# A change to a kernel

A Trainium2 kernel in raw Bass. Each change is traced through the code before it is run; then its result is given, and at the end why.

## The inputs

From the reference program:

~~~python
kernel_name = 'mk_conv_preact_d2_conv_nchw128_r2_6216d5'
~~~

The reference program's inputs, by name, type and shape:

~~~text
x: float32 [2, 64, 128, 128]
L0_conv_e0b0c1: float32 [64, 64, 3, 3]
L0_conv_e0b0c2: float32 [64, 64, 3, 3]
L0_conv_e0b1c1: float32 [64, 64, 3, 3]
L0_conv_e0b1c2: float32 [64, 64, 3, 3]
L0_conv_e1b0c1: float32 [64, 64, 3, 3]
L0_conv_e1b0c2: float32 [64, 64, 3, 3]
L0_conv_e1b0ds: float32 [64, 64, 1, 1]
L0_conv_e1b1c1: float32 [64, 64, 3, 3]
L0_conv_e1b1c2: float32 [64, 64, 3, 3]
L0_conv_e2b0c1: float32 [64, 64, 3, 3]
L0_conv_e2b0c2: float32 [64, 64, 3, 3]
L0_conv_e2b0ds: float32 [64, 64, 1, 1]
L0_conv_e2b1c1: float32 [64, 64, 3, 3]
L0_conv_e2b1c2: float32 [64, 64, 3, 3]
L0_conv_dec0w: float32 [64, 64, 2, 2]
L0_conv_dec1w: float32 [64, 64, 2, 2]
L1_conv_w_off: float32 [18, 64, 3, 3]
L1_conv_b_off: float32 [18]
L1_conv_w_def: float32 [64, 64, 3, 3]
~~~

## The kernel

This version passes the check below. Parts that the changes do not touch are left out, as marked.

~~~python
from contextlib import ExitStack
import numpy as np
import concourse.bass as bass
from concourse import mybir
F32 = mybir.dt.float32
BF16 = mybir.dt.bfloat16
I32 = mybir.dt.int32
ACT = mybir.ActivationFunctionType
ALU = mybir.AluOpType
AX = mybir.AxisListType
P = 128
BN_S = float(1.0 / np.sqrt(1.0 + 0.001))
IMAGES, CH, H0, W0 = 2, 64, 128, 128
BANK = 512
RING = 4
GN_EPS = 1e-5
BLOCKS = 4
K = 3
TAPS = K * K
PS = 4
# ... lines 21 to 23 left out
PHASES = PS
QUADS = W0 // PHASES + 2
SLOTS = 4
# ... lines 27 to 32 left out
WINDOWS = PATCHES // 2 + 1
OFFC = 2 * TAPS
PARTS = 3
# ... lines 36 to 38 left out
HALF_W = W0 // 2
OFF_STRIP = PARTS * 2 * PS * HALF_W
# ... lines 41 to 49 stand in the diff
EDGE_PITCH = W0 + 2
GROUP_BLOCKS = [(0, 3), (3, 6), (6, 9), (9, 12), (12, 14), (14, 16)]
# ... lines 52 to 58 left out
COLS = 12
# ... lines 60 to 66 left out
class Level:
    def __init__(self, side, step):
        self.side = side
        self.rows = side // BLOCKS
        self.step = step
        self.steps = self.rows // self.step
        self.cols = self.step * side
# ... lines 74 to 90 stand in the diff
PE_AT, PE_TILES = {}, 0
for _n, _t in LAYERS:
# ... lines 93 to 104 stand in the diff
LAYER_OF = [(name, t) for name, tiles in LAYERS for t in range(tiles)]
def loop(eng, start, end):
    if end - start == 1:
        yield start
# ... lines 109 to 115 stand in the diff
        at = 0
        def place(name, shape, dt, offset):
            return nc.alloc_sbuf_tensor_at(name, shape, dt, offset=offset)
# ... lines 119 to 123 left out
        class Map:
            def __init__(self, start):
                self.at = start
            def __call__(self, name, shape, dt=F32):
                t = place(name, shape, dt, self.at)
                self.at += size(shape, dt)
                assert self.at <= LIMIT, (name, self.at)
                return t
# ... lines 132 to 137 left out
        flag = m("flag", [1, 1], I32)
        maps_start = m.at
# ... lines 140 to 162 stand in the diff
        stats = m("stats", [P, 16, 6])
# ... lines 164 to 170 stand in the diff
        offs = m2("offs", [P, 2, IMAGES, OFF_COLS], BF16)
        win = m2("win", [P, 2, IMAGES, WINDOWS, CH])
# ... lines 173 to 178 left out
        m3 = Map(maps_start)
# ... lines 180 to 184 left out
        g_rows = m3("g_rows", [P, YSTEP, CH])
        g_hat_x = m3("g_hat_x", [P, BANK])
# ... lines 187 to 193 stand in the diff
        psum = E(nc.psum_tensor("psum", [P, 8, BANK], F32))
# ... lines 195 to 201 stand in the diff
        raw_in = [sem(f"raw_in{q}") for q in range(2)]
        x1_out = sem("x1_out")
        pe_tiles = sem("pe_tiles")
        act_tiles = sem("act_tiles")
        dve_tiles = sem("dve_tiles")
        dve_step = sem("dve_step")
# ... lines 208 to 213 left out
        rows_free = sem("rows_free")
        freed = sem("freed")
# ... lines 216 to 221 stand in the diff
        pm_out = [sem(f"pm_out{i}") for i in range(SLOTS)]
        off_ready = sem("off_ready")
        pool_step = sem("pool_step")
        off_split = sem("off_split")
        parts_out = [sem(f"parts_out{i}") for i in range(SLOTS)]
# ... lines 227 to 251 left out
        zeros_set = sem("zeros_set")
# ... lines 253 to 270 left out
        MARGIN, ONE = 16, 1
        ONE_SEMS = [final_rows, raw_added, g_hats, g_conv, g_sampled, g_abs, g_sum, g_taken]
        x1d = nc.dram_tensor("x1d", [IMAGES, CH, H0, W0], F32, kind="Internal").ap()
        pixd = nc.dram_tensor("pixd", [IMAGES, PADH, PHASES, QUADS, CH], F32, kind="Internal").ap()
        offd = nc.dram_tensor("offd", [IMAGES, ODD_AT, STRIPS + 2, PARTS * 2 * PS * HALF_W], BF16, kind="Internal").ap()
        RELU, IDENT = ACT.Relu, ACT.Identity
# ... lines 277 to 280 left out
        def band(t, level, slot, step):
            r0 = 1 + level.step * step
            return t[:, slot, r0:r0 + level.step, 1:1 + level.side]
        def eight_rows(t, n):
            r0 = 1 + 8 * (n % 2)
# ... lines 286 to 291 stand in the diff
                for row, quad in ((0, 0), (HALO + H0, QUADS - 1)):
                    above = pixd[b, row:row + HALO].rearrange("r s q c -> (r s q c)").rearrange("(p f) -> p f", p=P)
                    eng.dma_start(above, zeros[:, 0:above.shape[1]]).then_inc(MARGIN_SEMS[n], MARGIN)
# ... lines 295 to 300 left out
        def settled(eng):
            eng.sem_inc(carried, 1)
# ... lines 303 to 328 left out
        def _(sp):
            def load_x(b, q):
# ... lines 331 to 333 left out
                for loc in range(2):
                    r0 = 32 * (2 * (q // 2) + loc) + 16 * (q % 2)
                    src = x[bass.ds(b, 1), :, r0:r0 + 16, :].rearrange("b c r w -> (b c) r w")
                    sp.dma_start(quarter(X, q)[CH * loc:CH * loc + CH], src).then_inc(x_in[q], 16)
            def raw_rows(b, q):
                if q >= 2:
                    sp.wait_ge(raw_added, ONE + (b * 4 + q - 1))
# ... lines 341 to 348 stand in the diff
                    sp.dma_start(raw[CH * loc:CH * loc + CH, q % 2], src).then_inc(raw_in[q % 2], 16)
            def store_parts(b, n):
                sp.wait_ge(off_split, b * 8 + (n + 1 + SLOTS))
                batch, loc = divmod(n, 2)
                first = 1 + 8 * (2 * (batch // 2) + loc) + 4 * (batch % 2)
# ... lines 354 to 409 left out
            def sampling_constants():
                sp.wait_ge(rows_free, 4 * IMAGES + 4)
                sp.wait_ge(x1_out, MARGIN + IMAGES * 8 * 16)
                sp.dma_start(sels[:], sel).then_inc(sel_in, 16)
                for slot in range(2):
# ... lines 415 to 421 stand in the diff
                    x1_rows(b, q)
# ... lines 423 to 451 left out
            for counted in ONE_SEMS:
                sp.sem_inc(counted, ONE)
            sp.dma_start(gmats[:], gmat).then_inc(c_in, 16)
            sp.dma_start(idents[:], ident).then_inc(c_in, 16)
            sp.dma_start(boffs[:], boff).then_inc(c_in, 16)
# ... lines 457 to 466 stand in the diff
                image(b, next_x)
            image(IMAGES - 1, next_stage)
            sp.wait_ge(x1_out, MARGIN + (IMAGES * 8 * 16))
            for i in range(SLOTS):
                sp.wait_ge(pm_out[i], MARGIN + (IMAGES * 2 * 64))
# ... lines 472 to 542 left out
        def _(pe):
            def evicted(b, layer, tiles):
                if layer in ACT_AT:
                    pe.wait_ge(act_tiles, b * ACT_TILES + (RING + ACT_AT[layer] + tiles))
                else:
                    pe.wait_ge(dve_tiles, b * DVE_TILES + (DVE_AT[layer] + tiles))
                settled(pe)
            def bank_free(b, at):
# ... lines 551 to 553 left out
                else:
                    layer, t = LAYER_OF[at - RING]
                    evicted(b, layer, t + 1)
            def rows_in(src, level, stride, loc, slot, step, tap):
# ... lines 558 to 567 stand in the diff
                    for tap in range(TAPS):
                        for rg in range(2):
                            for cg in range(2):
                                slot = cg
                                o = psum[CH * cg:CH * cg + CH, (at + rg) % RING, 0:level.cols]
                                mm = pe.matmul(by_rows(o, level), w3s[CH * rg:CH * rg + CH, W_AT[layer], tap, :],
                                               rows_in(src, level, stride, rg, slot, step, tap), start=tap == 0,
                                               stop=tap == TAPS - 1, skip_group_check=True)
                            if tap == TAPS - 1:
                                mm.then_inc(pe_tiles, 1)
            def shortcut(b, layer, src, level, which, prev):
                if level is QUART:
                    evicted(b, prev, TILES_OF[prev])
                    bank_free(b, PE_AT[layer])
                    o = bank(PE_AT[layer] % RING).rearrange("p (s r w) -> p s r w", s=2, w=level.side)
                    rows = src[:, :, 1:1 + 2 * level.rows:2, 1:1 + 2 * level.side:2]
                    pe.matmul(o, wdss[:, which, :], rows, start=True, stop=True).then_inc(pe_tiles, 1)
# ... lines 585 to 591 stand in the diff
                    rows = src[:, t // 2, r0:r0 + 16:2, 1:1 + 2 * level.side:2]
                    pe.matmul(by_rows(bank(at % RING), level), wdss[:, which, :], rows, start=True,
                              stop=True).then_inc(pe_tiles, 1)
# ... lines 595 to 633 left out
            def turns(b, n):
                pe.wait_ge(turn_taken, b * 16 + (n + 1))
                settled(pe)
                pe.wait_ge(turn_ready, b * 16 + (n + 1))
                settled(pe)
                to = psum[:, TURN_BANK + n % 2, :].rearrange("p (l e c) -> p e l c", l=2, c=CH)
# ... lines 640 to 658 stand in the diff
                conv3(b, "e2b0c1", HX, HALF, QUART, "e1b1c2", 2)
                shortcut(b, "e2ds", HX, QUART, 1, "e1b1c2")
                conv3(b, "e2b0c2", QT, QUART, QUART, "e2b0c1")
                conv3(b, "e2b1c1", QX, QUART, QUART, "e2b0c2")
                conv3(b, "e2b1c2", QT, QUART, QUART, "e2b1c1")
# ... lines 664 to 669 stand in the diff
                    turns(b, 4 * batch + 3)
            def distances(s, r, slot, count, n):
                j, ky = r % 2, n // K
# ... lines 673 to 864 left out
        def _(act):
            def relu_rows(b, layer, dst, level):
                for pos, step in enumerate(ORDER[layer]):
                    for slot in range(2):
                        at = PE_AT[layer] + 2 * pos + slot
                        act.wait_ge(pe_tiles, b * PE_TILES + (at + 1))
                        src = by_rows(psum[:, at % RING, 0:level.cols], level)
                        ins = act.activation(band(dst, level, slot, step), src, RELU, scale=BN_S)
                        inner = slice(1, 1 + level.side)
                        if step == 0:
                            to, of = (slice(0, P), slice(0, P)) if slot else (slice(0, CH), slice(CH, P))
                            ins = act.activation(dst[to, 1 - slot, level.rows + 1, inner], src[of, 0, :], RELU, scale=BN_S)
                        if step == level.steps - 1:
                            to, of = (slice(CH, P), slice(0, CH)) if slot else (slice(0, P), slice(0, P))
                            ins = act.activation(dst[to, 1 - slot, 0, inner], src[of, level.step - 1, :], RELU, scale=BN_S)
                        ins.then_inc(act_tiles, 1)
# ... lines 881 to 923 left out
                act.wait_ge(act_tiles, b * ACT_TILES + (RING + ACT_AT["off"] + n + 1))
# ... lines 925 to 927 left out
            def take_turned(b, n):
                use, slot = n // 2, n // 2 % SLOTS
                if n % 2 == 0:
# ... lines 931 to 953 stand in the diff
                for batch in range(5):
# ... lines 955 to 1038 left out
            def g_unit(b, t, opar, u):
                with act.Fori(0, TAPS) as k:
                    tap = u * TAPS + k
                    act.wait_ge(g_dist, tap + 1)
                    act.wait_ge(g_hats, ONE + (tap * CHUNKS))
                    act.activation(g_hat_x[:], psum[:, 0, :], ACT.Abs).then_inc(g_abs, 1)
                    act.activation(g_y[:], psum[:, 1, :], ACT.Copy).then_inc(g_abs, 1)
            general(act, g_unit)
# ... lines 1047 to 1056 stand in the diff
            S_AT["gn2"], STEPS = STEPS, STEPS + 7
            S_AT["norm2"], STEPS = STEPS, STEPS + 4
            def halos(t, level, slot, step):
                inner, end = slice(1, 1 + level.side), level.rows + 1
                if step == 0 and slot == 0:
                    ins = dve.tensor_copy(t[0:CH, 0, end, inner], t[CH:P, 0, 1, inner])
                if step == 0 and slot == 1:
                    dve.tensor_copy(t[0:CH, 1, end, inner], t[CH:P, 1, 1, inner])
                    ins = dve.tensor_copy(t[CH:P, 0, end, inner], t[0:CH, 1, 1, inner])
                if step == level.steps - 1 and slot == 0:
                    dve.tensor_copy(t[CH:P, 0, 0, inner], t[0:CH, 0, level.rows, inner])
                    ins = dve.tensor_copy(t[0:CH, 1, 0, inner], t[CH:P, 0, level.rows, inner])
                if step == level.steps - 1 and slot == 1:
                    ins = dve.tensor_copy(t[CH:P, 1, 0, inner], t[0:CH, 1, level.rows, inner])
                return ins
# ... lines 1072 to 1094 left out
            def group_stats(b, j, s0):
# ... lines 1096 to 1112 left out
                dve.scalar_tensor_tensor(out=gn[:, 8:9], in0=gn[:, 7:8], scalar=gn[:, 7:8], in1=gn[:, 5:6], op0=ALU.mult,
                                         op1=ALU.mult).then_inc(dve_step, 1)
                step(5)
                dve.tensor_scalar(gn[:, 8:9], gn[:, 8:9], -0.5, 1.5, ALU.mult, ALU.add).then_inc(dve_step, 1)
                step(6)
# ... lines 1118 to 1134 stand in the diff
                for e in range(RUN):
                    dst = tp[:, n, P * e:P * e + P].rearrange("p (r f i) -> p r f i", r=4, f=PHASES)
                    ins = dve.tensor_scalar(dst, src[:, e], gn[:, 2:3], gn[:, 9:10], ALU.subtract, ALU.mult)
                ins.then_inc(turn_ready, 1)
# ... lines 1139 to 1167 left out
                dve.wait_ge(pe_tiles, b * PE_TILES + PE_AT["e1b0c2"])
# ... lines 1169 to 1176 left out
            def dec1_rows(b):
                dve.wait_ge(raw_added, ONE + (4 * b + 4))
                settled(dve)
                for n in range(4):
                    for u in range(4):
                        k, l = divmod(u, 2)
                        dve.wait_ge(act_tiles, b * ACT_TILES + (RING + ACT_AT["dec1"] + 4 * n + u + 1))
                        r0 = 1 + 16 * (n % 2) + k
                        rows = X[:, n // 2, r0:r0 + 15:2, 1 + l:1 + W0:2]
                        dve.tensor_tensor(rows, by_rows(tmp[:, u, :], HALF), rows, ALU.add).then_inc(dve_tiles, 1)
                    dve.wait_ge(dve_tiles, b * DVE_TILES + (DVE_AT["dec1"] + 4 * n + 4))
# ... lines 1188 to 1199 stand in the diff
                    for c in range(4):
                        ins = dve.bn_stats(stats[:, 4 * q + c, :], band(X, FULL, q // 2, 4 * (q % 2) + c))
                ins.then_inc(stats_in, 1)
# ... lines 1203 to 1211 stand in the diff
                add_relu_rows(b, "e2b0c2", QX, QUART)
# ... lines 1213 to 1340 left out
        def _(pool):
# ... lines 1342 to 1348 stand in the diff
                    def step(k):
                        pool.wait_ge(pool_step, b * 24 + (3 * n + k))
                        settled(pool)
                    pool.tensor_tensor(offr[:, u, :], off32[:, slot, :], offp[:, slot, 0, :], ALU.subtract).then_inc(pool_step, 1)
# ... lines 1353 to 1355 left out
                    pool.tensor_tensor(offp[:, slot, 2, :], offr[:, u, :], offp[:, slot, 1, :], ALU.subtract).then_inc(pool_step, 1)
                    step(3)
                    pool.nop().then_inc(off_split, 1)
            pool.wait_ge(strip_sum, STRIPS + 1)
# ... lines 1360 to 1367 stand in the diff
    wx = np.concatenate([np.tile(PHASES * (quad - 1) + HALO + phase + np.arange(n), WIN) for quad, phase, n in WIN_PARTS])
    for k in range(TAPS):
        ky, kx = divmod(k, K)
# ... lines 1371 to 1381 left out
    rows = PS * (QUAD + 2)
    r = np.zeros((P - CONST_AT, rows, HALF_W), np.float32)
    r[0] = 1.0
    for ky in range(K):
# ... lines 1386 to 1389 left out
        for kx in range(K):
# ... lines 1391 to 1397 left out
        ky, kx = divmod(k, K)
# ... lines 1399 to 1409 left out
    rows = 8 * np.arange(TILES8)[:, None, None] + 4 * np.arange(2)[None, :, None] + np.arange(4)[None, None, :]
    r[:, :, 1] = rows[..., None]
    return r.reshape(TILES8, 2, 3, BANK).astype(np.dtype("bfloat16"))
def kernel(**inputs):
# ... lines 1414 to 1416 left out
    by_in = lambda name: np.transpose(inputs[L0 + name], (1, 2, 3, 0))
    boff = np.zeros((P, 2), np.float32)
    boff[:, 1] = -(REACH - 2.0 ** -6)
    for at in range(0, P, ODD_AT):
        boff[at:at + OFFC, 0] = inputs[L1 + "b_off"]
# ... lines 1422 to 1427 stand in the diff
        for which in range(2):
            wds[half, which, half] = by_in(("e1b0ds", "e2b0ds")[which])[:, 0, 0]
            wdec[half, which, :, half] = np.transpose(inputs[L0 + ("dec0w", "dec1w")[which]], (0, 2, 3, 1)).reshape(CH, 4, CH)
    woff = np.zeros((CH, TAPS, ODD_AT), np.float32)
    woff[:, :, 0:OFFC] = np.transpose(inputs[L1 + "w_off"], (1, 2, 3, 0)).reshape(CH, TAPS, OFFC)
    wdef = np.transpose(inputs[L1 + "w_def"], (1, 2, 3, 0)).reshape(CH, TAPS, CH)
# ... lines 1434 to 1439 stand in the diff
        "woff": np.concatenate([woff, woff], 0),
        "boff": boff,
# ... lines 1442 to 1457 left out
~~~

## The check

Each version is built for the chip and then run in the instruction-level simulator with its race detector on. The run must end, and the outputs must be finite and agree with the reference within bounds. A version can fail by a data race, a semaphore race, a deadlock, NaN or inf, wrong values, a read of memory that it has not written, or a refusal by the build. The simulator fills memory that was never written with NaN and refuses most reads of bytes that still belong to an earlier tile.

## Change 1, to the kernel above

~~~diff
--- before.py
+++ after.py
@@ -41,9 +41,26 @@
 QUAD = 4
 OFF_COLS = (QUAD + 2) * PS * HALF_W
 ODD_AT = 32
-CONV3 = ["e0b0c1", "e0b0c2", "e0b1c1", "e0b1c2", "e1b0c1", "e1b0c2", "e1b1c1", "e1b1c2", "e2b0c1", "e2b0c2", "e2b1c1",
-         "e2b1c2"]
+PAIRED = ["e0b0c1", "e0b0c2", "e0b1c1", "e0b1c2"]
+CONV3 = ["e1b0c1", "e1b0c2", "e1b1c1", "e1b1c2", "e2b0c1", "e2b0c2", "e2b1c1", "e2b1c2"]
 W_AT = {name: n for n, name in enumerate(CONV3)}
+TERMS = 4
+V1, V2, V3, V4 = range(TERMS)
+CHUNK = 8
+PARTS_OF = 4
+STEPS_OF = PARTS_OF * len(PAIRED)
+PAIR_W = W0 // 2
+V_ROWS = H0 // BLOCKS + 2
+V_HIGH = 25
+V_AT = [V_HIGH, 0, V_HIGH, 0]
+CHUNKS_OF = [[0, 1, 2, 3], [1, 2, 3, 0], [2, 1, 0, 3], [1, 2, 3, 0]]
+MADE_IN = [[0, 1, 2, 3]] + CHUNKS_OF[:3]
+def chunks_needed(i, chunk, ky):
+    chunks = [chunk] + ([chunk - 1] if ky == 0 and chunk > 0 else []) + ([chunk + 1] if ky == 2 and chunk < PARTS_OF - 1 else [])
+    return max(MADE_IN[i].index(c) + 1 for c in chunks)
+def rows_by_need(i, chunk):
+    edge = lambda ky: (ky == 0 and chunk == 0 and i > 0) or (ky == 2 and chunk == PARTS_OF - 1)
+    return sorted(range(K), key=lambda ky: (edge(ky), chunks_needed(i, chunk, ky), ky != 1))
 UNITS = TAPS
 DIST_RING = 6
 TAP_PITCH = BANK + 2
@@ -74,17 +91,15 @@
 FULL, HALF, QUART = Level(H0, 4), Level(H0 // 2, 4), Level(H0 // 4, 8)
 def turned_from(first, steps):
     return [(first + n) % steps for n in range(steps)]
-ORDER = {"norm1": turned_from(7, 8), "e0b0c1": turned_from(0, 8), "e0b0c2": turned_from(1, 8), "e0b1c1": turned_from(2, 8), "e0b1c2": turned_from(3, 8),
-         "e1b0c1": turned_from(2, 4), "e1b0c2": turned_from(3, 4),
+ORDER = {"e1b0c1": turned_from(2, 4), "e1b0c2": turned_from(3, 4),
          "e1b1c1": turned_from(0, 4), "e1b1c2": turned_from(1, 4), "e2b0c1": [0], "e2b0c2": [0], "e2b1c1": [0],
          "e2b1c2": [0]}
 def tiles_needed(prev, prev_level, step, level, stride):
     lo, hi = level.step * step * stride - 1, (level.step * (step + 1) - 1) * stride + 1
     rows = [r % prev_level.rows for r in range(lo, hi + 1) if stride == 1 or r < prev_level.rows]
     return 2 * max(ORDER[prev].index(r // prev_level.step) + 1 for r in rows)
-NORM1 = [(slot, step) for step in ORDER["norm1"] for slot in range(2)]
 NORM2 = [(0, step) for step in (7, 0, 1, 2, 3, 4, 5, 6)] + [(1, step) for step in (0, 7, 1, 2, 3, 4, 5, 6)]
-LAYERS = [("e0b0c1", 16), ("e0b0c2", 16), ("e0b1c1", 16), ("e0b1c2", 16), ("e1b0c1", 8), ("e1ds", 4), ("e1b0c2", 8),
+LAYERS = [("e1b0c1", 8), ("e1ds", 4), ("e1b0c2", 8),
           ("e1b1c1", 8), ("e1b1c2", 8), ("e2b0c1", 2), ("e2ds", 1), ("e2b0c2", 2), ("e2b1c1", 2), ("e2b1c2", 2), ("dec0", 4),
           ("dec1", 16), ("off", 8)]
 TILES_OF = dict(LAYERS)
@@ -93,12 +108,12 @@
     PE_AT[_n] = PE_TILES
     PE_TILES += _t
 DVE_AT, DVE_TILES = {}, 0
-for _n, _t in [("norm1", 16), ("e0b0c2", 16), ("e0b1c2", 16), ("e1b0c2", 8), ("e1b1c2", 8), ("e2b0c2", 2), ("e2b1c2", 2),
+for _n, _t in [("e1b0c2", 8), ("e1b1c2", 8), ("e2b0c2", 2), ("e2b1c2", 2),
                ("dec0", 4), ("dec1", 16), ("norm2", 16)]:
     DVE_AT[_n] = DVE_TILES
     DVE_TILES += _t
 ACT_AT, ACT_TILES = {}, 0
-for _n, _t in [("e0b0c1", 16), ("e0b1c1", 16), ("e1b0c1", 8), ("e1ds", 4), ("e1b1c1", 8), ("e2b0c1", 2), ("e2ds", 1),
+for _n, _t in [("e1b0c1", 8), ("e1ds", 4), ("e1b1c1", 8), ("e2b0c1", 2), ("e2ds", 1),
                ("e2b1c1", 2), ("dec0", 4), ("dec1", 16), ("off", 8)]:
     ACT_AT[_n] = ACT_TILES
     ACT_TILES += _t
@@ -109,7 +124,7 @@
     elif end > start:
         with eng.Fori(start, end) as i:
             yield i
-def build(nc, x, w3, wds, wdec, woff, boff, wdef, wtaps, gmat, ident, sel, rampc, selg, places, out):
+def build(nc, x, w4, w3, wds, wdec, woff, boff, wdef, wtaps, gmat, ident, sel, rampc, selg, places, out):
     es = ExitStack()
     with es:
         E = es.enter_context
@@ -140,23 +155,8 @@
         def block_map(name, level):
             return m(name, [P, 2, level.rows + 2, level.side + 2])
         X = block_map("xm", FULL)
-        HX, HT = block_map("hxm", HALF), block_map("htm", HALF)
-        QX, QT = block_map("qxm", QUART), block_map("qtm", QUART)
-        T = block_map("tm", FULL)
-        w3s = m("w3s", [P, len(CONV3), TAPS, CH])
-        wdss = m("wdss", [P, 2, P])
-        wdecs = m("wdecs", [P, 2, 4, P])
+        u4 = m("u4", [P, len(PAIRED), TERMS, K, CH])
         woffs = m("woffs", [P, TAPS, ODD_AT])
-        split = Map(m.at)
-        raw = m("raw", [P, 2, 16, 128])
-        turn = Map(m.at)
-        tmp = m("tmp", [P, 4, BANK])
-        turned = turn("turned", [P, SLOTS, 2, BANK])
-        m.at = turn.at
-        offp = split("offp", [P, SLOTS, PARTS, BANK], BF16)
-        offr = split("offr", [P, 2, BANK])
-        off32 = m("off32", [P, SLOTS, BANK])
-        offa = m("offa", [P, BANK])
         boffs = m("boffs", [P, 2])
         gmats = m("gmats", [P, 128])
         idents = m("idents", [P, 128])
@@ -164,7 +164,31 @@
         mv = m("mv", [P, 2])
         gn = m("gn", [P, 12])
         zeros = m("zeros", [P, 256])
-        tp = m("tp", [P, 16, BANK])
+        zeros_b = m("zeros_b", [P, OFF_STRIP], BF16)
+        turned = Map(m.at)("turned", [P, SLOTS, 2, BANK])
+        stage = m("stage", [P, 2, 2, CHUNK, W0 + 2])
+        tmp = Map(m.at)("tmp", [P, 4, BANK])
+        mid = m("mid", [P, 2, 2, BANK])
+        V_ROW = 4 * 2 * TERMS * PAIR_W
+        low, turn, mids, high = Map(m.at), Map(m.at + V_HIGH * V_ROW), Map(m.at + V_HIGH * V_ROW), Map(m.at + V_ROWS * V_ROW)
+        V = m("v", [P, V_HIGH + V_ROWS, 2, TERMS, PAIR_W])
+        w4s = place("w4s", [P, len(PAIRED), TAPS, CH], F32, low.at)
+        offp = low("offp", [P, SLOTS, PARTS, BANK], BF16)
+        off32 = low("off32", [P, SLOTS, BANK])
+        offr = low("offr", [P, 2, BANK])
+        offa = low("offa", [P, BANK])
+        assert low.at <= turn.at
+        def half_map(name, level):
+            return high(name, [P, 2, level.rows + 2, level.side + 2])
+        HX, HT = half_map("hxm", HALF), half_map("htm", HALF)
+        QX, QT = half_map("qxm", QUART), half_map("qtm", QUART)
+        w3s = high("w3s", [P, len(CONV3), TAPS, CH])
+        wdss = high("wdss", [P, 2, P])
+        wdecs = high("wdecs", [P, 2, 4, P])
+        raw = mids("raw", [P, 2, 16, 128])
+        T = turn("tm", [P, 2, FULL.rows + 2, FULL.side + 2])
+        tp = turn("tp", [P, 16, BANK])
+        assert max(high.at, turn.at) <= m.at
         m2 = Map(maps_start)
         sels = m2("sels", [P, 2 * TAPS, P], BF16)
         wdefs = m2("wdefs", [P, TAPS, CH])
@@ -187,7 +211,6 @@
         g_y = m3("g_y", [P, BANK])
         g_t = m3("g_t", [P, YSTEP, BANK])
         g_hat = m3("g_hat", [P, YSTEP, BANK])
-        zeros_b = m("zeros_b", [P, OFF_STRIP], BF16)
         g_val = m3("g_val", [CH, BANK])
         g_x1 = m3("g_x1", [CH, BANK])
         g_out = m3("g_out", [CH, BANK])
@@ -195,7 +218,6 @@
         TURN_BANK, STAT_BANK = RING, RING + 2
         def sem(name):
             return E(nc.semaphore(name))
-        w_first = sem("w_first")
         w_in = sem("w_in")
         c_in = sem("c_in")
         x_in = [sem(f"x_in{q}") for q in range(4)]
@@ -216,6 +238,29 @@
         raw_added = sem("raw_added")
         final_rows = sem("final_rows")
         borders = sem("borders")
+        half_borders = sem("half_borders")
+        turn_borders = sem("turn_borders")
+        cleared = sem("cleared")
+        w4_in = sem("w4_in")
+        u_step = sem("u_step")
+        u_made = sem("u_made")
+        gn_ready = sem("gn_ready")
+        normed = sem("normed")
+        last_row = sem("last_row")
+        v_made = [sem(f"v{v + 1}_made") for v in range(TERMS)]
+        halo_top = sem("halo_top")
+        halo_bottom = sem("halo_bottom")
+        m2_made = sem("m2_made")
+        m3_made = sem("m3_made")
+        m2_copied = sem("m2_copied")
+        minus_made = sem("minus_made")
+        plus_made = sem("plus_made")
+        odd_made = sem("odd_made")
+        even_made = sem("even_made")
+        odd_taken = sem("odd_taken")
+        even_taken = sem("even_taken")
+        x_relu = sem("x_relu")
+        x_halo = sem("x_halo")
         turn_ready = sem("turn_ready")
         turn_done = sem("turn_done")
         turn_taken = sem("turn_taken")
@@ -286,6 +331,22 @@
             return t[:, n // 2, r0:r0 + 8, 1:1 + HALF.side]
         def quarter(t, n):
             return t[:, n // 2, 1 + 16 * (n % 2):17 + 16 * (n % 2), 1:129]
+        def v_rows(i, row, n):
+            return V[:, V_AT[i] + 1 + row:V_AT[i] + 1 + row + n]
+        def term(rows, v):
+            at, sign = ((0, 2), (1, 2), (2, 1), (1, 3))[v], (-1, 1, -1, -1)[v]
+            a, b = (rows[:, :, :, c:c + 2 * PAIR_W - 1:2] for c in at)
+            return a, b, ALU.add if sign > 0 else ALU.subtract
+        def pair_banks(n, odd):
+            first = 4 * (n % 2) + (0 if odd else 2)
+            return psum[:, first:first + 2, :]
+        def pair_rows(n, odd):
+            return pair_banks(n, odd).rearrange("p s (r j) -> p s r j", j=PAIR_W)
+        def every_other(rows, odd):
+            return rows[:, :, :, 1 + odd:1 + odd + 2 * PAIR_W - 1:2]
+        def x_chunk(chunk, first=0, n=CHUNK):
+            r0 = 1 + CHUNK * chunk + first
+            return X[:, :, r0:r0 + n, :]
         def margins(eng):
             n = 0
             for b in range(IMAGES):
@@ -341,8 +402,7 @@
                 else:
                     sp.wait_ge(raw_added, ONE + (b * 4))
                     settled(sp)
-                    for s in range(SLOTS):
-                        sp.wait_ge(parts_out[s], MARGIN + (b * 32))
+                    sp.wait_ge(even_made, b * STEPS_OF + STEPS_OF)
                 for loc in range(2):
                     r0 = 32 * (2 * (q // 2) + loc) + 16 * (q % 2)
                     src = x[bass.ds(b, 1), :, r0:r0 + 16, :].rearrange("b c r w -> (b c) r w")
@@ -415,7 +475,14 @@
                     for b in range(IMAGES):
                         sp.dma_start(offs[CONST_AT:P, slot, b], rampc).then_inc(sel_in, 16)
                 sp.dma_start(wdefs[:], wtaps).then_inc(sel_in, 16)
+            def weights(b):
+                sp.wait_ge(even_made, b * STEPS_OF + 3 * PARTS_OF)
+                for lo, hi in W_CHUNKS:
+                    sp.dma_start(w3s[:, lo:hi], w3[:, lo:hi]).then_inc(w_in, 16)
+                for dst, src in ((wdss, wds), (wdecs, wdec)):
+                    sp.dma_start(dst[:], src).then_inc(w_in, 16)
             def image(b, then):
+                weights(b)
                 for q in range(4):
                     raw_rows(b, q)
                 for q in range(4):
@@ -457,10 +524,7 @@
             sp.sem_inc(rows_free, 4)
             for q in range(4):
                 load_x(0, q)
-            for lo, hi in W_CHUNKS:
-                sp.dma_start(w3s[:, lo:hi], w3[:, lo:hi]).then_inc(w_in, 16)
-            for dst, src in ((wdss, wds), (wdecs, wdec), (woffs, woff)):
-                sp.dma_start(dst[:], src).then_inc(w_in, 16)
+            sp.dma_start(woffs[:], woff).then_inc(c_in, 16)
             sp.wait_ge(zeros_set, 1)
             margins(sp)
             for b in loop(sp, 0, IMAGES - 1):
@@ -558,10 +622,70 @@
                 ky, kx = divmod(tap, K)
                 r0, rows, side = level.step * step * stride + ky, level.step * stride, level.side * stride
                 return src[CH * loc:CH * loc + CH, slot, r0:r0 + rows:stride, kx:kx + side:stride]
+            def term_rows(b, i, chunk, v, ky):
+                pe.wait_ge(v_made[v], b * STEPS_OF + (PARTS_OF * i + chunks_needed(i, chunk, ky)))
+                if ky == 0 and chunk == 0:
+                    pe.wait_ge(halo_top, b * len(PAIRED) + (i + 1))
+                if ky == K - 1 and chunk == PARTS_OF - 1:
+                    pe.wait_ge(halo_bottom, b * len(PAIRED) + (i + 1))
+                settled(pe)
+            def products(i, n, chunk, v, ky, odd, start, stop):
+                at = V_AT[i] + CHUNK * chunk + ky
+                for rg in range(2):
+                    for cg in range(2):
+                        half = slice(CH * rg, CH * rg + CH)
+                        o = pair_banks(n, odd)[CH * cg:CH * cg + CH, rg].rearrange("p (r j) -> p r j", j=PAIR_W)
+                        mm = pe.matmul(o, u4[half, i, v, ky, :], V[half, at:at + CHUNK, cg, v, :], start=start, stop=stop,
+                                       skip_group_check=True)
+                return mm
+            def inner(b, i, p):
+                n, chunk = PARTS_OF * i + p, CHUNKS_OF[i][p]
+                kys = rows_by_need(i, chunk)
+                for few in (kys[:2], kys[2:]):
+                    for v, odd, taken, made in ((V2, True, odd_taken, m2_made), (V3, False, even_taken, m3_made)):
+                        for ky in few:
+                            if ky == kys[0]:
+                                pe.wait_ge(taken, b * STEPS_OF + (n + 1))
+                            term_rows(b, i, chunk, v, ky)
+                            mm = products(i, n, chunk, v, ky, odd, ky == kys[0], ky == kys[2])
+                        if ky == kys[2]:
+                            mm.then_inc(made, 1)
+            def outer(b, i, p):
+                n, chunk = PARTS_OF * i + p, CHUNKS_OF[i][p]
+                kys = rows_by_need(i, chunk)
+                for v, odd, seed, made in ((V4, True, minus_made, odd_made), (V1, False, plus_made, even_made)):
+                    pe.wait_ge(seed, b * STEPS_OF + (n + 1))
+                    for ky in kys:
+                        term_rows(b, i, chunk, v, ky)
+                        mm = products(i, n, chunk, v, ky, odd, False, ky == kys[2])
+                    mm.then_inc(made, 1)
+            def paired(b, i):
+                inner(b, i, 0)
+                inner(b, i, 1)
+                outer(b, i, 0)
+                for p in range(2, PARTS_OF):
+                    inner(b, i, p)
+                    outer(b, i, p - 1)
+                outer(b, i, PARTS_OF - 1)
+            def x_made(b, step):
+                if step is None:
+                    pe.wait_ge(x_relu, b * (2 * PARTS_OF) + 2 * PARTS_OF)
+                    settled(pe)
+                    return
+                chunks = [step, step - 1] if step else [0]
+                pe.wait_ge(x_relu, b * (2 * PARTS_OF) + (PARTS_OF + max(CHUNKS_OF[3].index(c) + 1 for c in chunks)))
+                if step == 0:
+                    pe.wait_ge(x_halo, b + 1)
+                settled(pe)
             def conv3(b, layer, src, src_level, level, prev, stride=1):
                 for pos, step in enumerate(ORDER[layer]):
                     at = PE_AT[layer] + 2 * pos
-                    evicted(b, prev, tiles_needed(prev, src_level, step, level, stride))
+                    if prev is None:
+                        x_made(b, step)
+                        pe.wait_ge(odd_taken, b * STEPS_OF + (STEPS_OF + 1))
+                        pe.wait_ge(even_taken, b * STEPS_OF + (STEPS_OF + 1))
+                    else:
+                        evicted(b, prev, tiles_needed(prev, src_level, step, level, stride))
                     bank_free(b, at + 1)
                     if layer in DVE_AT and at + 1 - RING >= 0 and LAYER_OF[at + 1 - RING][0] != LAYER_OF[at - RING][0]:
                         bank_free(b, at)
@@ -585,7 +709,7 @@
                     return
                 for t in range(4):
                     if t == 0:
-                        evicted(b, prev, TILES_OF[prev])
+                        x_made(b, None)
                     at = PE_AT[layer] + t
                     bank_free(b, at)
                     r0 = 1 + 16 * (t % 2)
@@ -640,19 +764,19 @@
                 for e in range(RUN):
                     mm = pe.transpose(to[:, e], tp[:, n, P * e:P * e + P], idents[:])
                 mm.then_inc(turn_done, 1)
-            pe.wait_ge(c_in, 3 * 16)
+            pe.wait_ge(c_in, 4 * 16)
             with pe.Fori(0, IMAGES) as b:
                 group_sums(2 * b)
-                pe.wait_ge(w_first, 16)
+                pe.wait_ge(u_made, 1)
+                pe.wait_ge(turn_taken, b * 16 + 2)
+                pe.wait_ge(act_tiles, b * ACT_TILES + RING)
                 settled(pe)
-                conv3(b, "e0b0c1", X, FULL, FULL, "norm1")
-                pe.wait_ge(w_in, W_DMAS * 16)
+                for i in range(len(PAIRED)):
+                    paired(b, i)
+                pe.wait_ge(w_in, b * (W_DMAS * 16) + W_DMAS * 16)
                 settled(pe)
-                conv3(b, "e0b0c2", T, FULL, FULL, "e0b0c1")
-                conv3(b, "e0b1c1", X, FULL, FULL, "e0b0c2")
-                conv3(b, "e0b1c2", T, FULL, FULL, "e0b1c1")
-                conv3(b, "e1b0c1", X, FULL, HALF, "e0b1c2", 2)
-                shortcut(b, "e1ds", X, HALF, 0, "e0b1c2")
+                conv3(b, "e1b0c1", X, FULL, HALF, None, 2)
+                shortcut(b, "e1ds", X, HALF, 0, None)
                 conv3(b, "e1b0c2", HT, HALF, HALF, "e1b0c1")
                 conv3(b, "e1b1c1", HX, HALF, HALF, "e1b0c2")
                 conv3(b, "e1b1c2", HT, HALF, HALF, "e1b1c1")
@@ -664,6 +788,7 @@
                 deconv0(b)
                 deconv1(b)
                 group_sums(2 * b + 1)
+                pe.wait_ge(turn_borders, b + 1)
                 for batch in range(4):
                     offsets(b, batch)
                     turns(b, 4 * batch + 2)
@@ -931,23 +1056,93 @@
                     act.wait_ge(pm_out[slot], MARGIN + (b * 128 + 64 * (use // SLOTS)))
                 act.wait_ge(turn_done, b * 16 + (n + 1))
                 act.activation(turned[:, slot, n % 2, :], psum[:, TURN_BANK + n % 2, :], ACT.Copy).then_inc(turn_taken, 1)
-            act.dma_start(w3s[:, 0], w3[:, 0]).then_inc(w_first, 16)
+            def copy_m2(b, n):
+                act.wait_ge(m2_made, b * STEPS_OF + (n + 1))
+                act.activation(mid[:, n % 2], pair_banks(n, True), ACT.Copy).then_inc(m2_copied, 1)
+            def relu_stage(b, i, p):
+                n = PARTS_OF * i + p
+                if n == 0:
+                    for s in range(SLOTS):
+                        act.wait_ge(pm_out[s], MARGIN + (b * 128))
+                if p >= 2:
+                    act.wait_ge(v_made[V1], b * STEPS_OF + (PARTS_OF * (i + 1) + (p - 1)))
+                for odd, made, taken in ((True, odd_made, odd_taken), (False, even_made, even_taken)):
+                    act.wait_ge(made, b * STEPS_OF + (n + 1))
+                    act.activation(every_other(stage[:, n % 2], odd), pair_rows(n, odd), RELU).then_inc(taken, 1)
+            def relu_x(b, i, p):
+                n = PARTS_OF * i + p
+                act.wait_ge(odd_taken, b * STEPS_OF + (n + 3))
+                act.wait_ge(even_taken, b * STEPS_OF + (n + 3))
+                rows = x_chunk(CHUNKS_OF[i][p])[:, :, :, 1:1 + W0]
+                act.activation(rows, rows, RELU).then_inc(x_relu, 1)
+            def x_top(b):
+                last = FULL.rows
+                act.wait_ge(x_relu, b * (2 * PARTS_OF) + (PARTS_OF + CHUNKS_OF[3].index(PARTS_OF - 1) + 1))
+                act.activation(X[CH:P, :, 0, 1:1 + W0], X[0:CH, :, last, 1:1 + W0], ACT.Copy)
+                act.activation(X[0:CH, 1, 0, 1:1 + W0], X[CH:P, 0, last, 1:1 + W0], ACT.Copy).then_inc(x_halo, 1)
+            def v_top(b, i):
+                if i == 0:
+                    act.wait_ge(last_row, 4 * b + 4)
+                else:
+                    act.wait_ge(v_made[V1], b * STEPS_OF + (PARTS_OF * i + MADE_IN[i].index(PARTS_OF - 1) + 1))
+                to, of = v_rows(i, -1, 1)[:, 0], v_rows(i, FULL.rows - 1, 1)[:, 0]
+                if i % 2:
+                    act.activation(to[:, 1], of[:, 0], ACT.Copy)
+                    act.activation(to[CH:P, 0], of[0:CH, 1], ACT.Copy)
+                else:
+                    act.activation(to[CH:P], of[0:CH], ACT.Copy)
+                    act.activation(to[0:CH, 1], of[CH:P, 0], ACT.Copy)
+                act.activation(to[0:CH, 0].rearrange("p v j -> p (v j)"), zeros[0:CH], ACT.Copy).then_inc(halo_top, 1)
+            def v_bottom(b, i):
+                act.wait_ge(v_made[V1], b * STEPS_OF + (PARTS_OF * i + MADE_IN[i].index(0) + 1))
+                to, of = v_rows(i, FULL.rows, 1)[:, 0], v_rows(i, 0, 1)[:, 0]
+                if i % 2:
+                    act.activation(to[:, 0], of[:, 1], ACT.Copy)
+                    act.activation(to[0:CH, 1], of[CH:P, 0], ACT.Copy)
+                else:
+                    act.activation(to[0:CH], of[CH:P], ACT.Copy)
+                    act.activation(to[CH:P, 0], of[0:CH, 1], ACT.Copy)
+                act.activation(to[CH:P, 1].rearrange("p v j -> p (v j)"), zeros[CH:P], ACT.Copy).then_inc(halo_bottom, 1)
+            def norm1(b):
+                act.wait_ge(gn_ready, b + 1)
+                for chunk, first, n in ((3, 7, 1), (0, 0, 8), (1, 0, 8), (2, 0, 8), (3, 0, 7)):
+                    rows = x_chunk(chunk, first, n)[:, :, :, 1:1 + W0]
+                    act.activation(rows, rows, IDENT, bias=gn[:, 10:11], scale=gn[:, 9:10]).then_inc(normed, 1)
+                    if chunk == 1:
+                        v_top(b, 0)
+            def paired(b, i):
+                take = relu_x if i % 2 else relu_stage
+                copy_m2(b, PARTS_OF * i)
+                copy_m2(b, PARTS_OF * i + 1)
+                v_bottom(b, i)
+                if i > 0:
+                    v_top(b, i)
+                take(b, i, 0)
+                for p in range(2, PARTS_OF):
+                    copy_m2(b, PARTS_OF * i + p)
+                    take(b, i, p - 1)
+                take(b, i, PARTS_OF - 1)
+            act.dma_start(w4s[:], w4).then_inc(w4_in, 16)
             act.nop().then_inc(act_tiles, RING)
+            act.nop().then_inc(odd_taken, 2)
+            act.nop().then_inc(even_taken, 2)
+            act.wait_ge(zeros_set, 1)
             act.nop().then_inc(turn_taken, 2)
-            act.wait_ge(c_in, 3 * 16)
+            act.wait_ge(c_in, 4 * 16)
             def image(b, last):
                 root(2 * b)
                 act.wait_ge(borders, 1)
-                relu_rows(b, "e0b0c1", T, FULL)
-                relu_rows(b, "e0b1c1", T, FULL)
+                norm1(b)
+                for i in range(len(PAIRED)):
+                    paired(b, i)
+                x_top(b)
+                act.wait_ge(half_borders, b + 1)
                 relu_rows(b, "e1b0c1", HT, HALF)
                 shortcut_rows(b, "e1ds", HX, HALF)
                 relu_rows(b, "e1b1c1", HT, HALF)
                 relu_rows(b, "e2b0c1", QT, QUART)
                 shortcut_rows(b, "e2ds", QX, QUART)
                 relu_rows(b, "e2b1c1", QT, QUART)
-                for s in range(SLOTS):
-                    act.wait_ge(pm_out[s], MARGIN + (b * 128))
                 relu_tmp(b, "dec0", 4, BN_S * BN_S)
                 relu_tmp(b, "dec1", 16, BN_S * BN_S)
                 root(2 * b + 1)
@@ -1047,10 +1242,8 @@
         @block.vector
         def _(dve):
             SHORTCUT = {"e1b0c2": "e1ds", "e2b0c2": "e2ds"}
-            ADDED = [("e0b0c2", X, FULL), ("e0b1c2", X, FULL), ("e1b0c2", HX, HALF), ("e1b1c2", HX, HALF),
-                     ("e2b0c2", QX, QUART)]
+            ADDED = [("e1b0c2", HX, HALF), ("e1b1c2", HX, HALF), ("e2b0c2", QX, QUART)]
             S_AT, STEPS = {"gn1": 0}, 7
-            S_AT["norm1"], STEPS = STEPS, STEPS + 4
             for _layer, _, _level in ADDED:
                 S_AT[_layer], STEPS = STEPS, STEPS + TILES_OF[_layer] + (4 if _level.steps > 1 else 2)
             S_AT["e2b1c2"], STEPS = STEPS, STEPS + TILES_OF["e2b1c2"]
@@ -1118,17 +1311,111 @@
                 dve.tensor_tensor(gn[:, 9:10], gn[:, 7:8], gn[:, 8:9], ALU.mult).then_inc(dve_step, 1)
                 step(7)
                 settled(dve)
-            def norm1(b):
-                s = S_AT["norm1"]
-                for slot, step in NORM1:
-                    rows = band(X, FULL, slot, step)
-                    ins = dve.tensor_scalar(rows, rows, gn[:, 2:3], gn[:, 9:10], ALU.subtract, ALU.mult)
-                    if step in (0, FULL.steps - 1):
-                        ins.then_inc(dve_step, 1)
-                        s += 1
-                        dve.wait_ge(dve_step, b * STEPS + s)
-                        ins = halos(X, FULL, slot, step)
-                    ins.then_inc(dve_tiles, 1)
+                if j == 0:
+                    dve.scalar_tensor_tensor(out=gn[:, 10:11], in0=gn[:, 2:3], scalar=-1.0, in1=gn[:, 9:10], op0=ALU.mult,
+                                             op1=ALU.mult).then_inc(gn_ready, 1)
+            def terms(b, i, pos, vs):
+                chunk = MADE_IN[i][pos]
+                first = PARTS_OF * i + pos
+                rows, n = CHUNK * chunk, CHUNK
+                if i == 0 and chunk == PARTS_OF - 1:
+                    n = CHUNK - 1
+                if i % 2:
+                    src = stage[:, (first - PARTS_OF) % 2]
+                else:
+                    src = x_chunk(chunk, 0, n)
+                for v in vs:
+                    a, c, op = term(src, v)
+                    dst = v_rows(i, rows, n)[:, :, :, v, :].rearrange("p r s j -> p s r j")
+                    dve.tensor_tensor(dst, a, c, op).then_inc(v_made[v], 1)
+            def inner_terms(b, i, pos):
+                if i == 0:
+                    dve.wait_ge(normed, 5 * b + (pos + 2))
+                elif i % 2:
+                    if i == 1 and pos == 0:
+                        for s in range(SLOTS):
+                            dve.wait_ge(parts_out[s], MARGIN + (b * 32))
+                        dve.wait_ge(off_split, b * 8 + SLOTS)
+                    dve.wait_ge(odd_taken, b * STEPS_OF + (PARTS_OF * (i - 1) + pos + 3))
+                    dve.wait_ge(even_taken, b * STEPS_OF + (PARTS_OF * (i - 1) + pos + 3))
+                else:
+                    dve.wait_ge(x_relu, b * (2 * PARTS_OF) + (pos + 1))
+                terms(b, i, pos, (V2, V3))
+            def outer_terms(b, i, pos):
+                terms(b, i, pos, (V4, V1))
+            def last_rows(b):
+                dve.wait_ge(normed, 5 * b + 1)
+                dve.wait_ge(turn_taken, b * 16 + 2)
+                dve.wait_ge(act_tiles, b * ACT_TILES + RING)
+                settled(dve)
+                src = x_chunk(PARTS_OF - 1, CHUNK - 1, 1)
+                for v in range(TERMS):
+                    a, c, op = term(src, v)
+                    dst = v_rows(0, FULL.rows - 1, 1)[:, :, :, v, :].rearrange("p r s j -> p s r j")
+                    dve.tensor_tensor(dst, a, c, op).then_inc(last_row, 1)
+            def sums(b, i, p):
+                n = PARTS_OF * i + p
+                dve.wait_ge(m2_copied, b * STEPS_OF + (n + 1))
+                dve.wait_ge(m3_made, b * STEPS_OF + (n + 1))
+                m2, m3 = mid[:, n % 2], pair_banks(n, False)
+                dve.tensor_tensor(pair_banks(n, True), m2, m3, ALU.subtract).then_inc(minus_made, 1)
+                dve.tensor_tensor(m3, m2, m3, ALU.add).then_inc(plus_made, 1)
+            def add_rows(b, i, p):
+                n = PARTS_OF * i + p
+                rows = x_chunk(CHUNKS_OF[i][p])
+                for odd, made, taken in ((True, odd_made, odd_taken), (False, even_made, even_taken)):
+                    dve.wait_ge(made, b * STEPS_OF + (n + 1))
+                    x_half = every_other(rows, odd)
+                    dve.tensor_tensor(x_half, pair_rows(n, odd), x_half, ALU.add).then_inc(taken, 1)
+            def paired(b, i):
+                if i == 0:
+                    last_rows(b)
+                    inner_terms(b, 0, 0)
+                    inner_terms(b, 0, 1)
+                    outer_terms(b, 0, 0)
+                    inner_terms(b, 0, 2)
+                    sums(b, 0, 0)
+                    outer_terms(b, 0, 1)
+                    inner_terms(b, 0, 3)
+                    sums(b, 0, 1)
+                    outer_terms(b, 0, 2)
+                    inner_terms(b, 1, 0)
+                    outer_terms(b, 0, 3)
+                else:
+                    sums(b, i, 0)
+                    outer_terms(b, i, 3)
+                    sums(b, i, 1)
+                    if i % 2:
+                        add_rows(b, i, 0)
+                    if i < 3:
+                        inner_terms(b, i + 1, 0)
+                for p in range(2, PARTS_OF):
+                    sums(b, i, p)
+                    if i % 2:
+                        add_rows(b, i, p - 1)
+                    if i < 3:
+                        outer_terms(b, i + 1, p - 2)
+                        inner_terms(b, i + 1, p - 1)
+                if i % 2:
+                    add_rows(b, i, PARTS_OF - 1)
+                if i < 3:
+                    outer_terms(b, i + 1, PARTS_OF - 2)
+                    inner_terms(b, i + 1, PARTS_OF - 1)
+            def conv_terms():
+                dve.wait_ge(w4_in, 16)
+                g = [w4s[:, :, kx:TAPS:K, :] for kx in range(K)]
+                u = [u4[:, :, v, :, :] for v in range(TERMS)]
+                dve.tensor_scalar(u[V1], g[0], BN_S, None, ALU.mult)
+                dve.tensor_scalar(u[V4], g[2], -BN_S, None, ALU.mult)
+                dve.tensor_tensor(u[V2], g[0], g[2], ALU.add).then_inc(u_step, 1)
+                dve.wait_ge(u_step, 1)
+                dve.tensor_tensor(u[V3], u[V2], g[1], ALU.subtract).then_inc(u_step, 1)
+                dve.wait_ge(u_step, 2)
+                dve.tensor_tensor(u[V2], u[V2], g[1], ALU.add).then_inc(u_step, 1)
+                dve.wait_ge(u_step, 3)
+                for i in range(len(PAIRED)):
+                    ins = dve.tensor_scalar(u4[:, i, V2:V4], u4[:, i, V2:V4], 0.5 * BN_S, None, ALU.mult)
+                ins.then_inc(u_made, 1)
             def turn_rows(n):
                 slot, g = divmod(n, 8)
                 src = X[:, slot, 1 + 4 * g:5 + 4 * g, 1:129].rearrange("p r (i e f) -> p e r f i", e=RUN, f=PHASES)
@@ -1188,12 +1475,10 @@
                     for c in range(4):
                         ins = dve.bn_stats(stats[:, 4 * n + c, :], band(X, FULL, n // 2, 4 * (n % 2) + c))
                     ins.then_inc(final_rows, 1)
-            for t in (X, HX, HT, QX, QT, T):
-                pads = t.shape[3] - 1
-                dve.memset(t[:, :, :, 0:pads + 1:pads], 0.0)
-                dve.memset(t[0:CH, 0, 0, 1:pads], 0.0)
-                ins = dve.memset(t[CH:P, 1, t.shape[2] - 1, 1:pads], 0.0)
-            ins.then_inc(borders, 1)
+            dve.memset(X[:, :, :, 0:W0 + 2:W0 + 1], 0.0)
+            dve.memset(X[0:CH, 0, 0, 1:1 + W0], 0.0)
+            dve.memset(stage[:, :, :, :, 0:W0 + 2:W0 + 1].rearrange("p u s r c -> p (u s r) c"), 0.0).then_inc(borders, 1)
+            conv_terms()
             with dve.Fori(0, IMAGES) as b:
                 for q in range(4):
                     dve.wait_ge(x_in[q], b * 32 + 32)
@@ -1203,9 +1488,8 @@
                 dve.wait_ge(stats_in, b + 1)
                 settled(dve)
                 group_stats(b, 0, S_AT["gn1"])
-                norm1(b)
-                add_relu_rows(b, "e0b0c2", X, FULL)
-                add_relu_rows(b, "e0b1c2", X, FULL)
+                for i in range(len(PAIRED)):
+                    paired(b, i)
                 add_relu_rows(b, "e1b0c2", HX, HALF)
                 add_raw(b)
                 add_relu_rows(b, "e1b1c2", HX, HALF)
@@ -1342,7 +1626,25 @@
             pool.memset(zeros_b[:], 0.0)
             pool.memset(zeros[:], 0.0).then_inc(zeros_set, 1)
             pool.nop().then_inc(off_split, SLOTS)
+            CLEARS = 3 * 5
+            def clear(b, k, t):
+                pads, half = t.shape[3] - 1, P - CH
+                for n, edge in enumerate((t[:, :, :, 0:pads + 1:pads], t[0:CH, 0, 0, 1:pads],
+                                          t[half:P, 1, t.shape[2] - 1, 1:pads])):
+                    pool.memset(edge, 0.0).then_inc(cleared, 1)
+                    pool.wait_ge(cleared, b * CLEARS + (3 * k + n + 1))
+                    settled(pool)
             with pool.Fori(0, IMAGES) as b:
+                pool.wait_ge(even_made, b * STEPS_OF + 3 * PARTS_OF)
+                settled(pool)
+                for k, t in enumerate((HX, HT, QX, QT)):
+                    clear(b, k, t)
+                pool.nop().then_inc(half_borders, 1)
+                pool.wait_ge(pe_tiles, b * PE_TILES + PE_AT["off"])
+                pool.wait_ge(raw_added, ONE + (4 * b + 4))
+                settled(pool)
+                clear(b, 4, T)
+                pool.nop().then_inc(turn_borders, 1)
                 for n in range(8):
                     u, slot = n % 2, n % SLOTS
                     pool.wait_ge(act_tiles, b * ACT_TILES + (RING + ACT_AT["off"] + n + 1))
@@ -1360,8 +1662,8 @@
             pool.memset(g_zero[:], 0.0)
             pool.memset(g_nought[:], 0.0).then_inc(g_const, 16)
     return nc
-W_CHUNKS = [(1, 4), (4, 8), (8, 12)]
-W_DMAS = len(W_CHUNKS) + 3
+W_CHUNKS = [(0, 4), (4, 8)]
+W_DMAS = len(W_CHUNKS) + 2
 def selectors():
     s = np.zeros((P, TAPS, 2, 2, WIN * WIN), np.float32)
     wy = np.concatenate([np.repeat(np.arange(WIN), n) for _, _, n in WIN_PARTS])
@@ -1422,6 +1724,7 @@
     part = np.arange(P)
     same_group = (part[:, None] % CH) // 2 == (part[None, :] % CH) // 2
     w3 = np.stack([by_in(n).reshape(CH, TAPS, CH) for n in CONV3], 1)
+    w4 = np.stack([by_in(n).reshape(CH, TAPS, CH) for n in PAIRED], 1)
     wds, wdec = np.zeros((P, 2, P), np.float32), np.zeros((P, 2, 4, P), np.float32)
     for loc in range(2):
         half = slice(CH * loc, CH * loc + CH)
@@ -1434,6 +1737,7 @@
     wtaps = np.concatenate([wdef, wdef], 0)
     arrays = {
         "x": inputs["x"],
+        "w4": np.concatenate([w4, w4], 0),
         "w3": np.concatenate([w3, w3], 0),
         "wds": wds,
         "wdec": wdec,
~~~

### Trace

1. Hunks in diff order.
- Tables: `PAIRED`, `V_AT = [25, 0, 25, 0]`, `CHUNKS_OF`, `MADE_IN`, shorter `CONV3`. The four full-size layers leave `LAYERS`, `ACT_AT`, `DVE_AT`.
- SBUF: `u4`, `stage`, `mid`, `V` are new. `turned`, `tmp`, `w4s`, `offp`, `off32`, half maps, `w3s`, `raw`, `T`, `tp` are overlays.
- Semaphores: `v_made`, `halo_top/bottom`, `m2_made`, `m3_made`, `odd/even_made`, `odd/even_taken`, `x_relu` and others.
- SP: weights reload per image, and the `raw` wait changes.
- PE: paired products in all eight PSUM banks.
- ACT: norm1, halos, relus, m2 copies.
- DVE: terms, sums, residual adds, weight transform, initial border memsets.
- Pool: clears half-map and `T` borders per image.
- Host: `w4`, `W_CHUNKS`.

2. Is the arithmetic right? `term` gives d0-d2, d1+d2, d2-d1, d1-d3. `conv_terms` gives g0, (g0+g1+g2)/2, (g0-g1+g2)/2 and -g2, each times BN_S. Even output is m1+m2+m3; odd is m2-m3+V4·(-g2). `V2:V4` selects indices 1 and 2 only, so V1 and V4 are scaled once. `u_step` values 1, 2, 3 order the in-place steps, and `u_made` follows. The algebra closes.

3. Is every V row protected where the two maps overlap? The low map uses positions 0..33 and the high map 25..58. Low chunk 3 sits at 25..32, and high chunk 0 at 26..33.
- i=1, pos 3 waits `odd_taken >= 6`, so four takes of layer 0 are over. Its readers are finished.
- Layer 2 makes chunks 1, 2, 3, 0; chunk 0 comes after `x_relu` 4, the end of layer 1.
- Layer 3's chunk 3 waits `odd_taken >= 14`, after all of layer 2.
- Halos follow two `copy_m2` calls of their own layer, hence after PE has left the previous one, except layer 0's top halo, which `norm1` makes after waiting `last_row`.

No overlap hazard remains here.

4. Are halo directions right? `products` reads half `rg`, slot `cg` and writes half `cg`, slot `rg`, so odd layers have block = 2*half+slot. `v_top` for odd i copies `of[:, 0]` to `to[:, 1]` and `of[0:CH, 1]` to `to[CH:P, 0]`: correct. The even form uses 2*slot+half, also correct. `x_top` fills the only halo that the stride-2 layer reads.

5. PSUM accumulation: does V4 add to the DVE seed? `inner` starts each bank and 64-partition half with `start=True` at `kys[0]`, setting the written bits. The Trainium skill's PSUM page says Vector writes leave those bits alone, so `start=False` in `outer` adds to `m2-m3` or `m2+m3`. `sums` has one PSUM input and one SBUF input. `m2_copied` and `m3_made` order it after both users.

6. Bank reuse: n and n+2 share four banks. The initial count is 2, and n=2 waits `taken >= 3`, one real take. n=15 waits 16, fourteen real takes. e1b0c1 waits 17, so n=14 in banks 0..3 is taken; n=15 uses 4..7, while the ring uses 0..3. Two engines increment `odd_taken`: ACT in layers 0 and 2, DVE in 1 and 3. `inner(1,1)` waits 6 before `outer(1,0)`, so ACT's four are in before DVE's first. No mixed increment can satisfy a wait early.

7. Deadlock trial, layer 0. DVE makes inner 0, 1, outer 0, inner 2, then `sums(0,0)`. PE `inner(0,0)` needs chunks 0 and 1, and `inner(0,1)` needs chunk 2. ACT copies both and passes `v_bottom` at V1 >= 1. `outer(0,0)` needs V1 pos 1, made before `inner_terms(0,3)`. Take 0 releases `inner_terms(1,0)`. At layer 1, `v_top` waits V1 >= 8, issued after `sums(1,0)`, whose m2 copy precedes the halo calls. Layer 3's `v_bottom` waits 15, already made. It advances.

8. Space overlays from V's start, `V_ROW` = 2048 B: turn and raw at 51200, high at 69632. High ends at 69632+19008+5440+18432+1024+4096 = 117632. T plus tp end at 51200+35360+32768 = 119328. V is 120832, so they fit. `weights` and the half clears wait `even_made` 12, the end of layer 2. `raw` waits 16. T's clear waits all PE tiles before "off" and the last `raw_added`. V in the next image waits `turn_taken` and `act_tiles`. Low terms wait `parts_out` and `off_split`. W_DMAS is 4, matching four DMAs. These reuses are ordered.

9. `turned` against `stage`. The lines are `turned = Map(m.at)("turned", [P, SLOTS, 2, BANK])` then `stage = m("stage", [P, 2, 2, CHUNK, W0 + 2])`. The temporary Map does not move `m.at`, so both start at the same byte. `turned` is 4*2*512*4 = 16384 B; `stage` is 2*2*8*130*4 = 16640 B.

Who writes stage's columns 0 and 129? The only writer is `dve.memset(stage[:, :, :, :, 0:W0 + 2:W0 + 1]...)`, before `dve.Fori(0, IMAGES)`. `relu_stage` writes `every_other`: odd=0 gives columns 1, 3..127 and odd=1 gives 2, 4..128. Neither reaches a border.

10. Image 0: the zeros are intact through layers 0 to 3. Late in image 0, `take_turned` writes `turned[:, slot, n % 2, :]` for n = 0..15, covering all four slots and both halves: bytes 0..16383 on all 128 partitions. Stage has 32 rows of 520 B. Row 0's column 0 is byte 0 and its column 129 is byte 516; all borders of rows 0..30 are overwritten, as is row 31's column 0 at 16120.

Image 1: `relu_stage` at n=0 waits `pm_out`, so `turned` is drained, but nothing rezeros. `stage` is a new name, and every line naming it would appear in the diff; no second memset appears. Pool's `clear` covers HX, HT, QX, QT and T only.

11. Consequence: at i=1, `terms` takes V1's first operand from columns 0, 2, ..126 and V4's second from 3, 5, ..129. In image 1 column 0 holds a normalised value from image 0 instead of 0. e0b0c2 is wrong in output columns 0 and 127; layer 3 repeats this, and the downstream convolutions spread it inward. The bytes are written, finite and ordered by `pm_out`, `turn_taken` and the stage waits, so this is neither a NaN nor a race.

12. Other overlays with persistent contents: `mid`/`tmp` has no borders, X keeps its own memory and `zeros` is not overlaid before the sampling maps, and `w4s` is consumed before the low V writes. `w3s` is reloaded each image. Only stage's padding relies on surviving an overlay. `offa`'s uses are left out.

13. Weighing: synchronisation, PSUM seeding and space close on the printed lines. The lost zero borders of `stage` in image 1 occur on every schedule, with values of order one at padding positions. The forecast is finite but wrong output for the second image.

Verdict before the run: it gives wrong values (chance of passing: 5 in 100).

### Result

The version read memory that it had not written, or went out of bounds.

~~~text
RuntimeError: Attempt to read data for sbuf tensor stage_64 (id: 22) accessed memory that's potentially conflicting with
  - turned_63 (line 133, 
~~~

## Trying a fix

Steps 9 to 11 found this fault. The message, cut after `line 133`, names `stage_64` reading bytes last written as `turned_63`: border columns 0 and 129, zeroed only before the image loop. Each image must rezero them after the `pm_out` waits and before layer 1 reads `stage`.

~~~diff
--- before.py
+++ after.py
@@ -1065,4 +1065,6 @@
                     for s in range(SLOTS):
                         act.wait_ge(pm_out[s], MARGIN + (b * 128))
+                    edges = stage[:, :, :, :, 0:W0 + 2:W0 + 1].rearrange("p u s r c -> p (u s r) c")
+                    act.activation(edges, zeros[:, 0:edges.shape[1] * 2].rearrange("p (n c) -> p n c", c=2), ACT.Copy)
                 if p >= 2:
                     act.wait_ge(v_made[V1], b * STEPS_OF + (PARTS_OF * (i + 1) + (p - 1)))
~~~

ACT writes 32 by 2 border zeros per partition, from 64 of the 256 columns of `zeros`, once `turned` is drained. The later increments of `odd_taken` and `even_taken` cover that write before DVE reads it. No count or space total moves, and image 0 is ordered by `borders`. The remaining risk is a second fault in image 1, where the other overlays are reused for the first time. Chance of passing: 77 in 100.

The patched version passed the check.

The pass confirms that rezeroing `stage` in each image cures the fault; it was not run on a chip. No overlap is given up. The message names the two tensors only; the border columns and the image follow from the code. The stores that drain `turned` and raise `pm_out` are in left-out lines; `take_turned` waits for the same semaphores before it refills a slot. The one-time `dve.memset` of `stage` is now redundant for its zeros, though it still increments `borders`. "Each image must rezero them" is too strong: separate bytes for `turned` would also do. "reused for the first time" is false: image 0 already places the half maps over V.

## Why change 1 failed

The check's statement gives the deciding rule: most reads of bytes that still belong to an earlier tile are refused, whatever values they hold. Before the change the relus of `e0b0c1` and `e0b1c1` wrote `T`, whose bytes no other printed tensor used inside the image loop, so borders zeroed once stayed zero there. A chip would be harmed: by the code, image 1 would convolve old image values in place of zero padding (not run).

The trace in hindsight. Steps 9 and 10 reached the true cause with the right bytes. The error is in the outcome forecast in step 13 and in the verdict: finite wrong output. Step 11 rightly rules out a NaN and a race, but those are only two of the listed failures, and it leaves the refusal of the read unweighed. The forecast assumes that the simulator returns whatever the bytes hold. Step 10 had already shown that another tensor was the last writer of the borders, except for column 129 of row 31, and that nothing in `stage` rewrote them. Under the check as printed, that settles a refusal before any output is compared. Step 11's value argument describes what a chip would compute, which no run shows. The patched version passed with only the borders rezeroed, so the run showed no second fault.

To carry over. When a change overlays a buffer whose padding is set once before a loop, list the bytes that each iteration fails to rewrite. If another tensor wrote them last, this checker refuses most reads of them before values are compared.
